# A change to a kernel

A Trainium2 kernel in Tile. Each change is traced through the code before it is run; then its result is given, and at the end why.

## The inputs

From the reference program:

~~~python
kernel_name = 'mk_recurrent_d1_jaxref_r8_8e566e'
~~~

The reference program's inputs, by name, type and shape:

~~~text
L0_attn_inputs: float32 [8, 512, 128]
L0_attn_W_qkv: float32 [128, 4096]
L0_attn_W_out: float32 [2048, 128]
L0_ffn_gate_w: float32 [128, 8]
L0_ffn_gate_b: float32 [8]
L0_ffn_w1: float32 [8, 128, 512]
L0_ffn_b1: float32 [8, 512]
L0_ffn_w2: float32 [8, 512, 128]
L0_ffn_b2: float32 [8, 128]
~~~

## The kernel

This version passes the check below. Lines that stand in the diff are not repeated here, as marked.

~~~python
# ... lines 1 to 5 stand in the diff
from concourse import mybir
# ... lines 7 to 12 stand in the diff
AX = mybir.AxisListType
PSUM = bass.MemoryType.PSUM
DRAM = bass.MemoryType.DRAM
B, S, D = 8, 512, 128
NH, HD = 32, 64
NPAIR = NH // 2
E, FF = 8, 512
NT = B * S // 128
WSC = 64.0
# ... lines 22 to 212 stand in the diff
    nc.vector.memset(zer, 0.0)
    NB = 3
# ... lines 215 to 244 stand in the diff
        if r == 1:
            t1 = wk.tile([128, 2, 2, 512], F16, tag="t1", name=f"t1_{t}", bufs=3)
            t2 = t2s[(t // 2) % NB]
            for j in range(2):
                h = slice(64 * j, 64 * j + 64)
                dma(t1[0:64, :, j, :], qh[h])
                dma(t1[64:128, :, j, :], qh[h])
            for j in range(2):
                h = slice(64 * j, 64 * j + 64)
                dma(t2[0:64, :, j, :], ql[h])
            for a in range(2):
                st["q", t - 1 + a] = (t1[:, a], t2[:, a])
# ... lines 257 to 266 stand in the diff
        kb = kbs[(t // 2) % NB]
        for j in range(2):
            h = slice(64 * j, 64 * j + 64)
            dma(ka[0:64, j, :], kh[h])
            dma(ka[64:128, j, :], kl[h])
            dma(kb[0:64, j, :], kh[h])
        for j in range(2):
            st["k", t + j] = (ka[:, j, :], kb[:, j, :])
# ... lines 275 to 281 stand in the diff
        v = st["vt"]
# ... lines 283 to 293 stand in the diff
            return []
# ... lines 295 to 305 stand in the diff
        t1, _ = st["q", t]
        ka, _ = st["k", t]
        if ("m", t) not in st:
            st["m", t] = wk.tile([128, 8], F32, tag="m", name=f"m{t}")
        m = st["m", t]
        ps = ps_ms.tile([128, 512], F32, tag="ms", name=f"mx{t}_{fill}")
        o = 0
        regs = []
        for j, i in fill:
            n = 128 * (i + 1)
            nc.tensor.matmul(ps[:, o : o + n], t1[:, j, 128 * i : 128 * i + 128], ka[:, 0:n],
                             start=True, stop=True)
            regs.append((j, i, o, n))
            o += n
        for j, i, o, n in regs:
            scr = wk.tile([128, 512], BF16, tag="scr", name=f"scr{t}_{j}_{i}")
            nc.vector.tensor_tensor_reduce(
                scr[:, 0:n], ps[:, o : o + n], tab[:, 2 * (p % 2) + j, 512 - n : 512],
                1.0, -3.0e38, ALU.add, ALU.max, m[:, 4 * j + i : 4 * j + i + 1])
    def max_pieces(t):
        if not 0 <= t < NTT:
            return []
        r = [lambda f=f: max_fill(t, f) for f in FILLS]
        def fin():
            mr = wk.tile([128, 8], F16, tag="mr", name=f"mr{t}")
            nc.vector.scalar_tensor_tensor(mr, st.pop(("m", t)), -1.0 / CM, nsq[:, t % 2, :],
                                           ALU.mult, ALU.add)
            st["mr", t] = mr
        r.append(fin)
        return r
    def mrow(t):
        if not 0 <= t < NTT:
            return
        ps = ps_ms.tile([8, 128], F16, tag="ms", name=f"mt{t}")
        nc.tensor.transpose(ps, st.pop(("mr", t)), id16)
        ms = wk.tile([8, 128], F16, tag="mT", name=f"mT{t}")
        nc.scalar.copy(ms, ps)
        dma(st["q", t][1][64:65].rearrange("o j c -> o (j c)"), ms)
    OFF = [384, 0, 1024, 896]
    def sc_mm(ps, t, j, kt, q0, n):
        t1, t2 = st["q", t]
        ka, kb = st["k", t]
        ks = slice(128 * kt, 128 * kt + 128)
        nc.tensor.matmul(ps, ka[:, ks], t1[:, j, q0 : q0 + n], start=True, stop=False)
        nc.tensor.matmul(ps, kb[:, ks], t2[:, j, q0 : q0 + n], start=False, stop=True)
    def exp(t, o, ps):
# ... lines 352 to 358 stand in the diff
        for a, kt in enumerate(kts):
            for j in range(2):
                sc_mm(ps[:, a, j, :], t, j, kt, 128 * kt, 128)
        f = ps.rearrange("p a j q -> p (a j) q")
        nc.vector.tensor_tensor(f, f, dmask.rearrange("p (o q) -> p o q", o=1).to_broadcast([128, 4, 128]),
                                ALU.min)
        if u == 0:
            o = P[:, :, 0:768].rearrange("p j (a c) -> p a j c", c=384)[:, :, :, 0:128]
        else:
            o = P[:, :, 896:1152].rearrange("p j (a c) -> p a j c", c=128)
        exp(t, o, ps)
    def sc_off(t, kt, js):
        P = st["P", t]
        n = 384 - 128 * kt
        ps = ps_sc.tile([128, len(js), n], F32, tag="sc", name=f"sco{t}_{kt}_{js[0]}")
        for a, j in enumerate(js):
            sc_mm(ps[:, a, :], t, j, kt, 128 * kt + 128, n)
        exp(t, P[:, js[0] : js[-1] + 1, OFF[kt] + 128 : OFF[kt] + 128 + n], ps)
    def presum(t):
        P = st["P", t]
        s = wk.tile([128, 2, 384], F32, tag="S", name=f"S{t}")
        a = OFF[0] + 128
        nc.gpsimd.tensor_add(s, P[:, :, a : a + 384], P[:, :, OFF[1] : OFF[1] + 384])
        nc.gpsimd.tensor_add(s[:, :, 128:384], s[:, :, 128:384], P[:, :, OFF[2] : OFF[2] + 256])
        nc.gpsimd.tensor_add(s[:, :, 256:384], s[:, :, 256:384], P[:, :, OFF[3] : OFF[3] + 128])
        st["S", t] = s
    def sc_pieces(t):
        if not 0 <= t < NTT:
            return []
        return [
            lambda: sc_diag(t, 0),
            lambda: sc_diag(t, 1),
            lambda: sc_off(t, 0, [0]),
            lambda: sc_off(t, 0, [1]),
            lambda: sc_off(t, 1, [0, 1]),
            lambda: (sc_off(t, 2, [0, 1]), presum(t)),
        ]
    def av_kt(t, kt):
        if kt == 0:
            st["av", t] = ps_av.tile([128, 512], F32, tag="av", name=f"av{t}")
        ps, P, v = st["av", t], st["P", t], st["v", t]
        n = 512 - 128 * kt
        for j in range(2):
            nc.tensor.matmul(ps[64 * j : 64 * j + 64, 128 * kt : 512], v[:, kt, :],
                             P[:, j, OFF[kt] : OFF[kt] + n], start=kt == 0, stop=kt == 3,
                             skip_group_check=True)
        if kt == 3:
            o = wk.tile([128, 512], F32, tag="O", name=f"O{t}", bufs=6)
            nc.scalar.copy(o, ps)
            st["O", t] = o
    def den(t):
        P, s = st.pop(("P", t)), st.pop(("S", t))
        ps = ps_ms.tile([128, 256], F32, tag="ms", name=f"den{t}")
        a = OFF[0]
        for j in range(2):
            nc.tensor.matmul(ps[64 * j : 64 * j + 32, 0:128], ones32, P[:, j, a : a + 128], start=True, stop=True,
                             skip_group_check=True)
        for j in range(2):
            nc.tensor.matmul(ps[64 * j : 64 * j + 32, 128:256], ones32, s[:, j, 0:128], start=True, stop=True,
                             skip_group_check=True)
# ... lines 419 to 425 stand in the diff
            r = wk.tile([128, 16], F32, tag="R", name=f"R{t}", bufs=3)
            dma(r, d[0:128:32].rearrange("p a f -> p (a f)"))
            st["R", t // 2] = r
    def av_pieces(t):
        if not 0 <= t < NTT:
            return []
        return [lambda kt=kt: av_kt(t, kt) for kt in range(4)] + [lambda: den(t)]
    def recip(g):
        if not 0 <= g < NTT // 2:
            return
        r = st.pop(("R", g))
        nc.vector.reciprocal(r, r)
        d2 = dr.tile([128, 16], F32, tag="d2", name=f"d2_{g}")
        dma(d2, r)
        rb = wk.tile([128, 2, 512], F32, tag="RB", name=f"RB{g}")
        f = d2.rearrange("(j h a b) f -> j a h (b f)", j=2, h=2, a=2)
        for j in range(2):
            for a in range(2):
                dma(rb[64 * j : 64 * j + 64, a, :].rearrange("p (h c) -> p h c", h=2),
                    f[j : j + 1, a].to_broadcast([64, 2, 256]))
        for a in range(2):
            st["RB", 2 * g + a] = rb[:, a, :]
    def normalise(t):
        if not 0 <= t < NTT:
            return
        o = st["O", t]
        nc.gpsimd.tensor_mul(o, o, st.pop(("RB", t)))
    def outproj(t):
        if not 0 <= t < NTT:
            return
        b, p = divmod(t, NPAIR)
        o = st.pop(("O", t))
        if p == 0:
# ... lines 459 to 489 stand in the diff
        for k in (("q", t), ("k", t), ("v", t - 1)):
            st.pop(k, None)
def _consts():
    f16, f32 = np.float16, np.float32
    c = np.arange(512)
    p = np.arange(128)
    tab = np.zeros((128, 4, 512), f32)
    rel = (c[None, :] - 384 - p[:, None]).astype(np.float64)
    us = [U0 * 2.0 ** (-(n + 1) / 4.0) for n in range(4)]
    for n in range(4):
        tab[:, n, :] = np.where(rel <= 0, us[n] * rel, -BIG)
    kq = p[:, None] <= p[None, :]
    dmask = np.where(kq, BIG, -BIG).astype(f32)
    kext = np.zeros((64, 2, 512), f16)
    for r in range(2):
        parts = []
        for j in range(2):
            v = us[2 * r + j] * c
            l3 = []
            for _ in range(3):
                h = v.astype(f16)
                l3.append(h)
                v = v - h.astype(np.float64)
            parts.append(l3)
        kext[0, r] = CM
        for n in range(3):
            for j in range(2):
                kext[1 + 2 * n + j, r] = parts[j][n]
    qext = np.zeros((64, 2, 512), f16)
    for n in range(3):
        for j in range(2):
            qext[1 + 2 * n + j, j] = 1.0
    nsq = np.zeros((128, 2, 8), f32)
    for r in range(2):
        for j in range(2):
# ... lines 525 to 539 stand in the diff
    for n, a in arrs:
        feed["in_" + n] = a
        args.append(nc.dram_tensor("in_" + n, a.shape, mybir.dt.from_np(a.dtype), kind="ExternalInput").ap())
    args.append(nc.dram_tensor("out_0", (B, S, D), F32, kind="ExternalOutput").ap())
    with tile.TileContext(nc) as tc:
        moe_attention(tc, *args)
    r = run_bass_kernel_spmd(nc, [feed], core_ids=[0])
    return r.results[0]["out_0"]
~~~

## The check

Each version is built for the chip and then run in the instruction-level simulator with its race detector on. The run must end, and the outputs must be finite and agree with the reference within bounds. A version can fail by a data race, a semaphore race, a deadlock, NaN or inf, wrong values, a read of memory that it has not written, or a refusal by the build. The simulator fills memory that was never written with NaN and refuses most reads of bytes that still belong to an earlier tile. Tile gives a tile its slot at its first write; tiles of one tag take their slots in the order in which the code first writes them, while other ready work may be reordered; a deadlock over slots is found when the kernel is built.

## Change 1, to the kernel above

~~~diff
--- before.py
+++ after.py
@@ -1,5 +1,6 @@
 import math
 from contextlib import ExitStack
+import ml_dtypes
 import numpy as np
 import concourse.bass as bass
 import concourse.tile as tile
@@ -7,6 +8,7 @@
 from concourse._compat import with_exitstack
 F32 = mybir.dt.float32
 F16 = mybir.dt.float16
+I32 = mybir.dt.int32
 BF16 = mybir.dt.bfloat16
 AF = mybir.ActivationFunctionType
 ALU = mybir.AluOpType
@@ -22,191 +24,122 @@
 U0 = 16.0
 CM = 16384.0
 BIG = 1.0e30
+TS = 256
+NTL = (2 * B * S + E * (TS - 1)) // TS
+NSLOT = NTL * TS
+NTH = B * S // TS
+SUB = TS // 128
 @with_exitstack
 def moe_attention(
     ctx: ExitStack,
     tc: tile.TileContext,
     x_d, wqkv_d, wout_d, gw_d, gb_d, w1_d, b1_d, w2_d, b2_d,
-    id_d, tab_d, dmask_d, kext_d, qext_d, nsq_d, iota_d,
+    id_d, tab_d, dmask_d, kext_d, qext_d, nsq_d, iota_d, up_d, thr_d, tau_d, par_d,
     out_d,
 ):
     nc = tc.nc
     cp = ctx.enter_context(tc.tile_pool(name="const", bufs=1))
-    def const(shape, dt, name):
-        return cp.tile(shape, dt, tag=name, name=name)
-    xf = x_d.rearrange("b (i p) d -> p (b i) d", p=128)
-    of = out_d.rearrange("b (i p) d -> p b i d", p=128)
-    ident = const([128, 128], F32, "ident")
-    nc.sync.dma_start(ident, id_d)
-    xTh = const([128, B * S], F16, "xTh")
-    xTl = const([128, B * S], F16, "xTl")
-    g_all = const([128, NT, D], F32, "g_all")
-    wqh = const([128, 4096], F16, "wqh")
-    wql = const([128, 4096], F16, "wql")
-    with tc.tile_pool(name="m1", bufs=1) as m1, tc.tile_pool(name="m2", bufs=2) as m2, \
-            tc.tile_pool(name="m3", bufs=3) as m3, \
-            tc.tile_pool(name="mps", bufs=4, space=PSUM) as mps, \
-            tc.tile_pool(name="mpo", bufs=2, space=PSUM) as mpo:
-        x_all = m1.tile([128, NT, D], F32, tag="x_all", name="x_all")
-        for c in range(8):
-            nc.sync.dma_start(x_all[:, 4 * c : 4 * c + 4, :], xf[:, 4 * c : 4 * c + 4, :])
-        gw = m1.tile([128, E], F32, tag="gw", name="gw")
-        nc.sync.dma_start(gw, gw_d)
-        gb = m1.tile([128, E], F32, tag="gb", name="gb")
-        nc.sync.dma_start(gb, gb_d.rearrange("(o e) -> o e", o=1).to_broadcast([128, E]))
-        iota = m1.tile([128, NT, E], F32, tag="iota", name="iota")
-        nc.sync.dma_start(iota, iota_d)
-        b1T = m1.tile([128, E, 4], F32, tag="b1T", name="b1T")
-        nc.sync.dma_start(b1T, b1_d.rearrange("e p c -> p e c"))
-        b2f = m1.tile([1, E, D], F32, tag="b2f", name="b2f")
-        nc.sync.dma_start(b2f, b2_d.rearrange("(o e) d -> o e d", o=1))
-        w1h = m1.tile([128, E, FF], F16, tag="w1h", name="w1h")
-        w1l = m1.tile([128, E, FF], F16, tag="w1l", name="w1l")
-        w2h = m1.tile([128, E, 4, D], F16, tag="w2h", name="w2h")
-        w2l = m1.tile([128, E, 4, D], F16, tag="w2l", name="w2l")
-        def load_split(h, l, src, nm):
-            st = m2.tile([128, 512], F32, tag="wst", name=nm, bufs=4)
-            nc.sync.dma_start(st, src)
-            nc.scalar.activation(h, st, AF.Copy, scale=WSC)
-            nc.vector.scalar_tensor_tensor(l, st, WSC, h, ALU.mult, ALU.subtract)
-        mv = m1.tile([128, NT, 2], F32, tag="mv", name="mv")
-        for n in range(NT):
-            st6 = m3.tile([128, 6], F32, tag="st6", name=f"st6_{n}")
-            nc.vector.bn_stats(st6, x_all[:, n, :])
-            nc.vector.bn_aggr(mv[:, n, :], st6)
-        eps = m1.tile([128, 1], F32, tag="eps", name="eps")
-        nc.vector.memset(eps, 1e-5)
-        rstd = m1.tile([128, NT], F32, tag="rstd", name="rstd")
-        nc.scalar.activation(rstd, mv[:, :, 1], AF.Sqrt, bias=eps)
-        nc.vector.reciprocal(rstd, rstd)
-        gwh = m1.tile([128, E], F16, tag="gwh", name="gwh")
-        gwl = m1.tile([128, E], F16, tag="gwl", name="gwl")
-        nc.vector.tensor_scalar(gwh, gw, WSC, None, ALU.mult)
-        nc.vector.scalar_tensor_tensor(gwl, gw, WSC, gwh, ALU.mult, ALU.subtract)
-        lg = m1.tile([128, NT, E], F32, tag="lg", name="lg")
-        for b in range(B):
-            pt = mps.tile([128, 512], F32, tag="mp", name=f"pt{b}")
-            for i in range(4):
-                n = 4 * b + i
-                xn = m3.tile([128, D], F32, tag="xn", name=f"xn{n}")
-                nc.vector.tensor_scalar(xn, x_all[:, n, :], mv[:, n, 0:1], rstd[:, n : n + 1],
-                                        ALU.subtract, ALU.mult)
-                nc.tensor.transpose(pt[:, 128 * i : 128 * i + 128], xn, ident)
-            c = slice(512 * b, 512 * b + 512)
-            nc.scalar.activation(xTh[:, c], pt, AF.Copy)
-            nc.vector.tensor_tensor(xTl[:, c], pt, xTh[:, c], ALU.subtract)
-            pg = mpo.tile([128, 4, E], F32, tag="po", name=f"pg{b}")
-            for i in range(4):
-                t = slice(512 * b + 128 * i, 512 * b + 128 * i + 128)
-                nc.tensor.matmul(pg[:, i, :], xTh[:, t], gwh, start=True, stop=False)
-                nc.tensor.matmul(pg[:, i, :], xTh[:, t], gwl, start=False, stop=False)
-                nc.tensor.matmul(pg[:, i, :], xTl[:, t], gwh, start=False, stop=True)
-            nc.vector.scalar_tensor_tensor(
-                lg[:, 4 * b : 4 * b + 4, :], pg, 1.0 / WSC,
-                gb.rearrange("p (o e) -> p o e", o=1).to_broadcast([128, 4, E]),
-                ALU.mult, ALU.add)
-            e = b
-            load_split(w1h[:, e, :], w1l[:, e, :], w1_d[e], f"w1s{e}")
-            load_split(w2h[:, e], w2l[:, e],
-                       w2_d[e].rearrange("(c p) d -> p c d", p=128), f"w2s{e}")
-        def m1t(nm, w=E):
-            return m1.tile([128, NT, w], F32, tag=nm, name=nm)
-        def bc(a):
-            return a.to_broadcast([128, NT, E])
-        mx = [m1t("mx0", 1), m1t("mx1", 1)]
-        oh = [m1t("oh0"), m1t("oh1")]
-        cand, idx = m1t("cand"), m1t("idx", 1)
-        cur = lg
-        for r in range(2):
-            nc.vector.tensor_reduce(mx[r], cur, AX.X, ALU.max)
-            nc.vector.tensor_tensor(cand, cur, bc(mx[r]), ALU.not_equal)
-            nc.vector.scalar_tensor_tensor(cand, cand, 8.0, iota, ALU.mult, ALU.add)
-            nc.vector.tensor_reduce(idx, cand, AX.X, ALU.min)
-            nc.vector.tensor_tensor(oh[r], iota, bc(idx), ALU.is_equal)
-            if r == 0:
-                cur = m1t("cur")
-                nc.vector.scalar_tensor_tensor(cur, oh[0], -BIG, lg, ALU.mult, ALU.add)
-        e2 = m1t("e2", 1)
-        nc.vector.tensor_sub(e2, mx[1], mx[0])
-        nc.scalar.activation(e2, e2, AF.Exp)
-        wt1 = m1t("wt1", 1)
-        nc.vector.tensor_scalar(wt1, e2, 1.0, None, ALU.add)
-        nc.vector.reciprocal(wt1, wt1)
-        nc.vector.tensor_mul(e2, e2, wt1)
-        comb = m1t("comb")
-        nc.vector.tensor_tensor(oh[0], oh[0], bc(wt1), ALU.mult)
-        nc.vector.tensor_tensor(oh[1], oh[1], bc(e2), ALU.mult)
-        nc.vector.tensor_add(comb, oh[0], oh[1])
-        b2h = m1.tile([1, E, D], F16, tag="b2h", name="b2h")
-        b2l = m1.tile([1, E, D], F16, tag="b2l", name="b2l")
-        nc.vector.tensor_scalar(b2h, b2f, WSC, None, ALU.mult)
-        nc.vector.scalar_tensor_tensor(b2l, b2f, WSC, b2h, ALU.mult, ALU.subtract)
-        one1 = m1.tile([1, 128], F16, tag="one1", name="one1")
-        nc.vector.memset(one1, 1.0)
-        nc.vector.tensor_scalar(comb, comb, 1.0 / WSC, None, ALU.mult)
-        def layer1(b, e):
-            c = slice(512 * b, 512 * b + 512)
-            hh = m2.tile([128, 4, 512], F16, tag="hh", name=f"hh{b}_{e}")
-            hl = m2.tile([128, 4, 512], F16, tag="hl", name=f"hl{b}_{e}")
-            for f in range(4):
-                fs = slice(128 * f, 128 * f + 128)
-                ph = mps.tile([128, 512], F32, tag="mp", name=f"ph{b}_{e}_{f}")
-                nc.tensor.matmul(ph, w1h[:, e, fs], xTh[:, c], start=True, stop=False)
-                nc.tensor.matmul(ph, w1h[:, e, fs], xTl[:, c], start=False, stop=False)
-                nc.tensor.matmul(ph, w1l[:, e, fs], xTh[:, c], start=False, stop=True)
-                h32 = m3.tile([128, 512], F32, tag="h32", name=f"h32{b}_{e}_{f}")
-                nc.scalar.activation(h32, ph, AF.Gelu, bias=b1T[:, e, f : f + 1], scale=1.0 / WSC)
-                nc.gpsimd.tensor_copy(hh[:, f, :], h32)
-                nc.vector.tensor_sub(hl[:, f, :], h32, hh[:, f, :])
-            return hh, hl
-        def layer2(b, e, hh, hl):
-            po = mpo.tile([128, 4, D], F32, tag="po", name=f"po{b}_{e}")
-            for i in range(4):
-                t = slice(128 * i, 128 * i + 128)
-                nc.tensor.matmul(po[:, i, :], one1, b2h[:, e, :], start=True, stop=False)
-                nc.tensor.matmul(po[:, i, :], one1, b2l[:, e, :], start=False, stop=False)
-                for f in range(4):
-                    nc.tensor.matmul(po[:, i, :], hh[:, f, t], w2h[:, e, f, :], start=False, stop=False)
-                    nc.tensor.matmul(po[:, i, :], hh[:, f, t], w2l[:, e, f, :], start=False, stop=False)
-                    nc.tensor.matmul(po[:, i, :], hl[:, f, t], w2h[:, e, f, :], start=False, stop=f == 3)
-            for i in range(4):
-                n = 4 * b + i
-                if e == 0:
-                    nc.vector.tensor_scalar(g_all[:, n, :], po[:, i, :], comb[:, n, e : e + 1], None, ALU.mult)
-                else:
-                    nc.vector.scalar_tensor_tensor(g_all[:, n, :], po[:, i, :], comb[:, n, e : e + 1],
-                                                   g_all[:, n, :], ALU.mult, ALU.add)
-        pend = None
-        for b in range(B):
-            for e in range(E):
-                r = layer1(b, e)
-                if pend is not None:
-                    layer2(*pend)
-                pend = (b, e, *r)
-                if b == 1:
-                    load_split(wqh[:, 512 * e : 512 * e + 512], wql[:, 512 * e : 512 * e + 512],
-                               wqkv_d[:, 512 * e : 512 * e + 512], f"wqs{e}")
-        layer2(*pend)
-        for b in range(B):
-            nc.scalar.activation(g_all[:, 4 * b : 4 * b + 4, :], g_all[:, 4 * b : 4 * b + 4, :], AF.Silu)
-    ap = ctx.enter_context(tc.tile_pool(name="ap", bufs=1))
     wk = ctx.enter_context(tc.tile_pool(name="wk", bufs=2))
     dr = ctx.enter_context(tc.tile_pool(name="dr", bufs=4, space=DRAM))
+    dc = ctx.enter_context(tc.tile_pool(name="dc", bufs=1, space=DRAM))
     ps_sc = ctx.enter_context(tc.tile_pool(name="ps_sc", bufs=3, space=PSUM))
     ps_ms = ctx.enter_context(tc.tile_pool(name="ps_ms", bufs=3, space=PSUM))
     ps_av = ctx.enter_context(tc.tile_pool(name="ps_av", bufs=1, space=PSUM))
     ps_out = ctx.enter_context(tc.tile_pool(name="ps_out", bufs=1, space=PSUM))
+    def dma(o, i):
+        nc.sync.dma_start(o, i)
     def acon(shape, dt, name, src=None):
-        t = ap.tile(shape, dt, tag=name, name=name)
+        t = cp.tile(shape, dt, tag=name, name=name)
         if src is not None:
-            nc.sync.dma_start(t, src)
+            dma(t, src)
         return t
-    tab = acon([128, 4, 512], F32, "tab", tab_d)
+    NTT = B * NPAIR
+    st = {}
+    xf = x_d.rearrange("b (i p) d -> p (b i) d", p=128)
+    of = out_d.rearrange("b (i p) d -> p b i d", p=128)
+    def load_x(b):
+        t = wk.tile([128, 4, D], F32, tag="xg", name=f"x{b}")
+        dma(t, xf[:, 4 * b : 4 * b + 4, :])
+        return t
+    x0 = load_x(0)
+    ident = acon([128, 128], F32, "ident", id_d)
+    wqh = acon([128, 4096], F16, "wqh")
+    wql = acon([128, 4096], F16, "wql")
+    def wst(src, nm):
+        t = wk.tile([128, 512], F32, tag="wst", name=nm)
+        dma(t, src)
+        return t
+    def split(h, l, t):
+        nc.scalar.activation(h, t, AF.Copy, scale=WSC)
+        nc.vector.scalar_tensor_tensor(l, t, WSC, h, ALU.mult, ALU.subtract)
+    def w_chunk(c):
+        cs = slice(512 * c, 512 * c + 512)
+        split(wqh[:, cs], wql[:, cs], wst(wqkv_d[:, cs], f"wq{c}"))
+    w_first = [(c, wst(wqkv_d[:, 512 * c : 512 * c + 512], f"wq{c}")) for c in (4, 0)]
+    gw = acon([128, E], F32, "gw", gw_d)
+    gb = acon([128, E], F32, "gb", gb_d.rearrange("(o e) -> o e", o=1).to_broadcast([128, E]))
+    id16 = acon([128, 128], F16, "id16")
+    nc.vector.tensor_copy(id16, ident)
+    eps = acon([128, 1], F32, "eps")
+    nc.vector.memset(eps, 1e-5)
+    mv = acon([128, NT, 2], F32, "mv")
+    rstd = acon([128, NT], F32, "rstd")
+    lg = acon([128, NT, E], F32, "lg")
+    xts = {}
+    xn_dr = dc.tile([B, 128, 4, 2 * D], F16, tag="xn_dr", name="xn_dr")
+    gwh = acon([128, E], F16, "gwh")
+    gwl = acon([128, E], F16, "gwl")
+    def stats(b, x):
+        for i in range(4):
+            n = 4 * b + i
+            s6 = wk.tile([128, 6], F32, tag="s6", name=f"s6_{n}")
+            nc.vector.bn_stats(s6, x[:, i, :])
+            nc.vector.bn_aggr(mv[:, n, :], s6)
+    def rst(n0, n1):
+        nc.scalar.activation(rstd[:, n0:n1], mv[:, n0:n1, 1], AF.Sqrt, bias=eps)
+        nc.vector.reciprocal(rstd[:, n0:n1], rstd[:, n0:n1])
+    def x_t(b, xr, tag):
+        ps = ps_ms.tile([128, 2, 512], F16, tag="ms", name=f"p{tag}{b}")
+        for a in range(2):
+            for i in range(4):
+                nc.tensor.transpose(ps[:, a, 128 * i : 128 * i + 128], xr[:, i, D * a : D * a + D], id16)
+        xt = wk.tile([128, 2, 512], F16, tag=tag, name=f"{tag}{b}", bufs=2 if tag == "xT" else 1)
+        nc.scalar.copy(xt, ps)
+        xts[b] = xt
+        return xt
+    def relay(b):
+        xr = wk.tile([128, 4, 2 * D], F16, tag="xr", name=f"xrr{b}", bufs=1)
+        dma(xr, xn_dr[b])
+        x_t(b, xr, "xT")
+    def ln(b, x):
+        xr = wk.tile([128, 4, 2 * D], F16, tag="xr", name=f"xr{b}", bufs=1)
+        for i in range(4):
+            n = 4 * b + i
+            nc.vector.tensor_scalar(x[:, i, :], x[:, i, :], mv[:, n, 0:1], rstd[:, n : n + 1],
+                                    ALU.subtract, ALU.mult)
+        nc.scalar.copy(xr[:, :, 0:D], x)
+        nc.vector.tensor_sub(xr[:, :, D : 2 * D], x, xr[:, :, 0:D])
+        dma(xn_dr[b], xr)
+        xt = x_t(b, xr, "xT" if b == 0 else "xTg")
+        pg = ps_ms.tile([128, 4, E], F32, tag="ms", name=f"pg{b}")
+        for i in range(4):
+            t = slice(128 * i, 128 * i + 128)
+            nc.tensor.matmul(pg[:, i, :], xt[:, 0, t], gwh, start=True, stop=False)
+            nc.tensor.matmul(pg[:, i, :], xt[:, 0, t], gwl, start=False, stop=False)
+            nc.tensor.matmul(pg[:, i, :], xt[:, 1, t], gwh, start=False, stop=True)
+        nc.vector.scalar_tensor_tensor(
+            lg[:, 4 * b : 4 * b + 4, :], pg, 1.0 / WSC,
+            gb.rearrange("p (o e) -> p o e", o=1).to_broadcast([128, 4, E]), ALU.mult, ALU.add)
+    nc.vector.tensor_scalar(gwh, gw, WSC, None, ALU.mult)
+    nc.vector.scalar_tensor_tensor(gwl, gw, WSC, gwh, ALU.mult, ALU.subtract)
+    stats(0, x0)
+    rst(0, 4)
+    ln(0, x0)
+    for c, t in w_first:
+        split(wqh[:, 512 * c : 512 * c + 512], wql[:, 512 * c : 512 * c + 512], t)
+    tab = acon([128, 4, 512], BF16, "tab", tab_d)
     dmask = acon([128, 128], F32, "dmask", dmask_d)
     nsq = acon([128, 2, 8], F32, "nsq", nsq_d)
-    wo = acon([128, NPAIR, D], F32, "wo", wout_d.rearrange("(p k) d -> k p d", k=128))
-    id16 = acon([128, 128], F16, "id16")
-    nc.vector.tensor_copy(id16, ident)
     ones32 = acon([128, 32], F32, "ones32")
     nc.vector.memset(ones32, 1.0)
     zer = acon([128, 512], F16, "zer")
@@ -215,30 +148,259 @@
     kbs, t2s = [], []
     for i in range(NB):
         kb = acon([128, 2, 512], F16, f"kb{i}")
-        nc.sync.dma_start(kb[64:128], kext_d)
+        dma(kb[64:128], kext_d)
         kbs.append(kb)
     for i in range(NB):
         t2 = acon([128, 2, 2, 512], F16, f"t2_{i}")
         for a in range(2):
-            nc.sync.dma_start(t2[64:128, a], qext_d)
+            dma(t2[64:128, a], qext_d)
         t2s.append(t2)
-    NTT = B * NPAIR
-    st = {}
-    def dma(o, i):
-        nc.sync.dma_start(o, i)
-    def proj(ps, w, c):
-        nc.tensor.matmul(ps, wqh[:, w], xTh[:, c], start=True, stop=False)
-        nc.tensor.matmul(ps, wqh[:, w], xTl[:, c], start=False, stop=False)
-        nc.tensor.matmul(ps, wql[:, w], xTh[:, c], start=False, stop=True)
+    wo = acon([128, NPAIR, D], F32, "wo", wout_d.rearrange("(p k) d -> k p d", k=128))
+    iota = acon([128, NT, E], F32, "iota", iota_d)
+    up = acon([128, 256], F16, "up", up_d)
+    thr = acon([128, NTH], F32, "thr", thr_d)
+    tau = acon([128, NTL], F32, "tau", tau_d)
+    par = acon([16, 2], F32, "par", par_d)
+    b1s = acon([8, 512], F32, "b1s", b1_d)
+    b2f = acon([16, D], F32, "b2f")
+    dma(b2f[0:8], b2_d)
+    dma(b2f[8:16], b2_d)
+    b2s = acon([16, D], F16, "b2s")
+    wd_dr = dc.tile([E, 128, 2048], F16, tag="wd", name="wd_dr")
+    xs_dr = dc.tile([NSLOT, 2 * D], F16, tag="xs", name="xs_dr")
+    ys_dr = dc.tile([NSLOT, D], F32, tag="ys", name="ys_dr")
+    def zero_fill(i):
+        v = xs_dr.rearrange("(n p) c -> p n c", p=128)
+        nt = NSLOT // 128
+        n0 = 13 * i
+        n1 = min(nt, n0 + 13)
+        if n0 < nt:
+            dma(v[:, n0:n1, :], zer[:, 0:256].rearrange("p (o c) -> p o c", o=1).to_broadcast([128, n1 - n0, 256]))
+    def w_expert(e, k):
+        t = wk.tile([128, 512], F32, tag="wst", name=f"we{e}_{k}")
+        if k == 0:
+            dma(t, w1_d[e])
+        else:
+            dma(t.rearrange("p (c d) -> p c d", c=4), w2_d[e].rearrange("(c p) d -> p c d", p=128))
+        o = wk.tile([128, 1024], F16, tag="weo", name=f"weo{e}_{k}", bufs=1)
+        split(o[:, 0:512], o[:, 512:1024], t)
+        dma(wd_dr[e][:, 1024 * k : 1024 * k + 1024], o)
+    def rt(nm, w=E, n=NT):
+        return cp.tile([128, n, w], F32, tag=nm, name=nm)
+    def bc(a):
+        return a.to_broadcast([128, NT, E])
+    wts = [rt("wt0", 1), rt("wt1", 1)]
+    slots = [cp.tile([128, NT], I32, tag=f"sl{r}", name=f"sl{r}") for r in range(2)]
+    te_i = cp.tile([1, NTL], I32, tag="te_i", name="te_i")
+    sel = cp.tile([16, NTL], F16, tag="sel", name="sel")
+    b1t = cp.tile([128, 4, NTL], F32, tag="b1t", name="b1t")
+    def route():
+        def tmp(nm, tag):
+            return wk.tile([128, NT, E], F32, tag=tag, name=nm)
+        mx = [rt("mx0", 1), rt("mx1", 1)]
+        oh = [tmp("oh0", "hh"), tmp("oh1", "hh")]
+        cand, cur2, idx = tmp("cand", "hl"), tmp("cur2", "hl"), rt("idx", 1)
+        def top(r, cur):
+            nc.vector.tensor_reduce(mx[r], cur, AX.X, ALU.max)
+            nc.vector.tensor_tensor(cand, cur, bc(mx[r]), ALU.not_equal)
+            nc.vector.scalar_tensor_tensor(cand, cand, 8.0, iota, ALU.mult, ALU.add)
+            nc.vector.tensor_reduce(idx, cand, AX.X, ALU.min)
+            nc.vector.tensor_tensor(oh[r], iota, bc(idx), ALU.is_equal)
+        top(0, lg)
+        yield
+        nc.vector.scalar_tensor_tensor(cur2, oh[0], -BIG, lg, ALU.mult, ALU.add)
+        top(1, cur2)
+        cnt = wk.tile([128, NT * E], F16, tag="cnt", name="cnt", bufs=1)
+        nc.vector.tensor_tensor(cnt, oh[0].rearrange("p n e -> p (n e)"), oh[1].rearrange("p n e -> p (n e)"), ALU.add)
+        e2 = rt("e2", 1)
+        nc.vector.tensor_sub(e2, mx[1], mx[0])
+        nc.scalar.activation(e2, e2, AF.Exp)
+        yield
+        nc.vector.tensor_scalar(wts[0], e2, 1.0, None, ALU.add)
+        nc.vector.reciprocal(wts[0], wts[0])
+        nc.vector.tensor_mul(wts[1], e2, wts[0])
+        ps = ps_ms.tile([128, 2, 256], F32, tag="ms", name="rank")
+        nc.tensor.matmul(ps[:, 0, :], up[:, 0:128], cnt, start=True, stop=True)
+        nc.tensor.matmul(ps[:, 1, :], up[:, 128:256], cnt, start=True, stop=True)
+        rank, tot = tmp("rank", "h32"), tmp("tot", "h32")
+        nc.vector.tensor_copy(rank.rearrange("p n e -> p (n e)"), ps[:, 0, :])
+        nc.vector.tensor_copy(tot.rearrange("p n e -> p (n e)"), ps[:, 1, :])
+        nc.vector.tensor_sub(rank, rank, tot)
+        yield
+        bufs_ = [tot, cand]
+        k = 1
+        while k < NT:
+            u, v = bufs_
+            nc.vector.tensor_copy(v[:, 0:k, :], u[:, 0:k, :])
+            nc.vector.tensor_add(v[:, k:NT, :], u[:, k:NT, :], u[:, 0 : NT - k, :])
+            bufs_ = [v, u]
+            k *= 2
+        incl = bufs_[0]
+        nc.vector.tensor_add(rank, rank, incl)
+        yield
+        gt = rt("gt", NTH, E)
+        nc.vector.tensor_tensor(gt, incl[:, NT - 1, :].rearrange("p (e o) -> p e o", o=1).to_broadcast([128, E, NTH]),
+                                thr.rearrange("p (o m) -> p o m", o=1).to_broadcast([128, E, NTH]), ALU.is_gt)
+        ta, tb = rt("ta", E, 1), rt("tb", E, 1)
+        te0 = rt("te0", E, 1)
+        nc.vector.tensor_reduce(te0.rearrange("p o e -> p e o"), gt, AX.X, ALU.add)
+        nc.vector.tensor_copy(ta, te0)
+        bufs_ = [ta, tb]
+        k = 1
+        while k < E:
+            u, v = bufs_
+            nc.vector.tensor_copy(v[:, :, 0:k], u[:, :, 0:k])
+            nc.vector.tensor_add(v[:, :, k:E], u[:, :, k:E], u[:, :, 0 : E - k])
+            bufs_ = [v, u]
+            k *= 2
+        ends, base = bufs_
+        nc.vector.tensor_sub(base, ends, te0)
+        nc.vector.tensor_scalar(base, base, float(TS), None, ALU.mult)
+        nc.vector.tensor_tensor(rank, rank, base.to_broadcast([128, NT, E]), ALU.add)
+        for r in range(2):
+            nc.vector.tensor_mul(oh[r], oh[r], rank)
+            nc.vector.tensor_reduce(idx, oh[r], AX.X, ALU.add)
+            nc.vector.tensor_copy(slots[r], idx.rearrange("p n o -> p (n o)"))
+        yield
+        ge = rt("ge", E - 1, NTL)
+        nc.vector.tensor_tensor(ge, tau.rearrange("p (t o) -> p t o", o=1).to_broadcast([128, NTL, E - 1]),
+                                ends[:, :, 0 : E - 1].to_broadcast([128, NTL, E - 1]), ALU.is_ge)
+        tef = rt("tef", 1, NTL)
+        nc.vector.tensor_reduce(tef, ge, AX.X, ALU.add)
+        tff = tef.rearrange("p t o -> p (t o)")
+        nc.vector.tensor_copy(te_i, tff[0:1])
+        sel32 = cp.tile([16, NTL], F32, tag="sel32", name="sel32")
+        nc.vector.tensor_scalar(sel32, tff[0:16], par[:, 0:1], None, ALU.is_equal)
+        nc.vector.tensor_copy(sel, sel32)
+        pb = ps_ms.tile([128, 4, NTL], F32, tag="ms", name="pb1")
+        for f in range(4):
+            nc.tensor.matmul(pb[:, f, :], b1s[:, 128 * f : 128 * f + 128], sel32[0:8], start=True, stop=True)
+        nc.scalar.copy(b1t, pb)
+        bh = cp.tile([16, D], F16, tag="b2h", name="b2h")
+        nc.vector.tensor_scalar(bh, b2f, WSC, None, ALU.mult)
+        nc.vector.tensor_scalar(b2f, b2f, WSC, None, ALU.mult)
+        bl = cp.tile([16, D], F32, tag="b2l", name="b2l")
+        nc.vector.scalar_tensor_tensor(bl, bh, par[:, 1:2], b2f, ALU.mult, ALU.subtract)
+        nc.vector.tensor_scalar(b2s, bl, -1.0, None, ALU.mult)
+        yield
+    def scatter(n):
+        b, i = divmod(n, 4)
+        t = wk.tile([128, 2 * D], F16, tag="xsc", name=f"xsc{n}")
+        dma(t, xn_dr[b][:, i, :])
+        for r in range(2):
+            nc.gpsimd.indirect_dma_start(
+                out=xs_dr[:, :], out_offset=bass.IndirectOffsetOnAxis(ap=slots[r][:, n : n + 1], axis=0),
+                in_=t, in_offset=None, bounds_check=NSLOT - 1, oob_is_err=False)
+            if r == 0:
+                yield
+    def moe_load(k):
+        _, vals = nc.values_load_multi_w_load_instructions(
+            te_i[0:1, k : k + 1], engines=[mybir.EngineType.SP], min_val=0, max_val=E - 1,
+            skip_runtime_bounds_check_because="a sum of seven zeros and ones")
+        w = wk.tile([128, 2048], F16, tag="mw", name=f"mw{k}")
+        dma(w, wd_dr[bass.ds(vals[0], 1)].rearrange("o p c -> (o p) c"))
+        x = wk.tile([128, SUB, 2 * D], F16, tag="mx", name=f"mx{k}")
+        dma(x, xs_dr[TS * k : TS * k + TS].rearrange("(i p) c -> p i c", p=128))
+        st["mw", k], st["mx", k] = w, x
+    def moe_tr(k):
+        x = st.pop(("mx", k))
+        ps = ps_ms.tile([128, 2, TS], F16, tag="ms", name=f"mtr{k}")
+        for a in range(2):
+            for i in range(SUB):
+                nc.tensor.transpose(ps[:, a, 128 * i : 128 * i + 128], x[:, i, D * a : D * a + D], id16)
+        t = wk.tile([128, 2, TS], F16, tag="mxT", name=f"mxT{k}")
+        nc.vector.tensor_copy(t, ps)
+        st["mxT", k] = t
+    FPB = 512 // TS
+    def moe_l1(k, g):
+        w, x = st["mw", k], st["mxT", k]
+        if g == 0:
+            st["hh", k] = wk.tile([128, 4, TS], F16, tag="hh", name=f"hh{k}")
+            st["hl", k] = wk.tile([128, 4, TS], F16, tag="hl", name=f"hl{k}")
+        hh, hl = st["hh", k], st["hl", k]
+        ps = ps_sc.tile([128, FPB, TS], F32, tag="sc", name=f"mh{k}_{g}")
+        h32 = wk.tile([128, FPB, TS], F32, tag="h32", name=f"h32{k}_{g}")
+        for a in range(FPB):
+            f = FPB * g + a
+            wh, wl = w[:, 128 * f : 128 * f + 128], w[:, 512 + 128 * f : 640 + 128 * f]
+            nc.tensor.matmul(ps[:, a, :], wh, x[:, 0, :], start=True, stop=False)
+            nc.tensor.matmul(ps[:, a, :], wh, x[:, 1, :], start=False, stop=False)
+            nc.tensor.matmul(ps[:, a, :], wl, x[:, 0, :], start=False, stop=True)
+        for a in range(FPB):
+            f = FPB * g + a
+            nc.scalar.activation(h32[:, a, :], ps[:, a, :], AF.Gelu, bias=b1t[:, f, k : k + 1], scale=1.0 / WSC)
+        fs = slice(FPB * g, FPB * g + FPB)
+        nc.gpsimd.tensor_copy(hh[:, fs, :], h32)
+        nc.vector.tensor_sub(hl[:, fs, :], h32, hh[:, fs, :])
+    def moe_l2(k):
+        w, hh, hl = st.pop(("mw", k)), st.pop(("hh", k)), st.pop(("hl", k))
+        st.pop(("mxT", k))
+        ps = ps_ms.tile([128, SUB, D], F32, tag="ms", name=f"my{k}")
+        for i in range(SUB):
+            t = slice(128 * i, 128 * i + 128)
+            nc.tensor.matmul(ps[:, i, :], sel[:, k : k + 1].to_broadcast([16, 128]), b2s, start=True, stop=False)
+            for f in range(4):
+                wh, wl = w[:, 1024 + 128 * f : 1152 + 128 * f], w[:, 1536 + 128 * f : 1664 + 128 * f]
+                nc.tensor.matmul(ps[:, i, :], hh[:, f, t], wh, start=False, stop=False)
+                nc.tensor.matmul(ps[:, i, :], hh[:, f, t], wl, start=False, stop=False)
+                nc.tensor.matmul(ps[:, i, :], hl[:, f, t], wh, start=False, stop=f == 3)
+        y = wk.tile([128, SUB, D], F32, tag="my", name=f"my{k}")
+        nc.scalar.activation(y, ps, AF.Copy, scale=1.0 / WSC)
+        dma(ys_dr[TS * k : TS * k + TS].rearrange("(i p) d -> p i d", p=128), y)
+    def moe():
+        for k in range(-2, NTL + 1):
+            if 0 <= k + 2 < NTL:
+                moe_load(k + 2)
+            if 0 <= k + 1 < NTL:
+                moe_tr(k + 1)
+            if 0 <= k < NTL:
+                for g in range(4 // FPB):
+                    moe_l1(k, g)
+            if 0 <= k - 1 < NTL:
+                moe_l2(k - 1)
+    def gather(b):
+        y = [wk.tile([128, 4, D], F32, tag=f"gy{r}", name=f"gy{b}_{r}", bufs=1) for r in range(2)]
+        for i in range(4):
+            n = 4 * b + i
+            for r in range(2):
+                nc.gpsimd.indirect_dma_start(
+                    out=y[r][:, i, :], out_offset=None, in_=ys_dr[:, :],
+                    in_offset=bass.IndirectOffsetOnAxis(ap=slots[r][:, n : n + 1], axis=0),
+                    bounds_check=NSLOT - 1, oob_is_err=False)
+                yield
+        g = wk.tile([128, 4, D], F32, tag="g", name=f"g{b}")
+        for i in range(4):
+            n = 4 * b + i
+            nc.vector.tensor_scalar(g[:, i, :], y[0][:, i, :], wts[0][:, n, :], None, ALU.mult)
+            nc.vector.scalar_tensor_tensor(g[:, i, :], y[1][:, i, :], wts[1][:, n, :], g[:, i, :], ALU.mult, ALU.add)
+        e = y[0]
+        nc.vector.tensor_scalar(e, g, -80.0, None, ALU.max)
+        nc.scalar.activation(e, e, AF.Exp, scale=-1.0)
+        yield
+        nc.vector.tensor_scalar(e, e, 1.0, None, ALU.add)
+        nc.vector.reciprocal(e, e)
+        nc.vector.tensor_mul(g, g, e)
+        st["g", b] = g
+        yield
+    def final(b):
+        s, g = st.pop(("s", b)), st.pop(("g", b))
+        x = load_x(b)
+        nc.gpsimd.tensor_mul(s, s, g)
+        nc.gpsimd.tensor_add(s, s, x)
+        dma(of[:, b], s)
+    def proj(ps, w, b):
+        nc.tensor.matmul(ps, wqh[:, w], xts[b][:, 0, :], start=True, stop=False)
+        nc.tensor.matmul(ps, wqh[:, w], xts[b][:, 1, :], start=False, stop=False)
+        nc.tensor.matmul(ps, wql[:, w], xts[b][:, 0, :], start=False, stop=True)
     def q_proj(t):
         b, p = divmod(t, NPAIR)
         r = t % 2
         ps = ps_ms.tile([128, 512], F32, tag="ms", name=f"q{t}")
-        proj(ps, slice(128 * p, 128 * p + 128), slice(512 * b, 512 * b + 512))
+        proj(ps, slice(128 * p, 128 * p + 128), b)
         sc = 2.0 ** (p // 2 - 1) / WSC
         if r == 0:
-            st["qh"] = wk.tile([128, 2, 512], F16, tag="qh", name=f"qh{t}")
-            st["ql"] = wk.tile([128, 2, 512], F16, tag="ql", name=f"ql{t}")
+            st["qh"] = wk.tile([128, 2, 512], F16, tag="qh", bufs=1, name=f"qh{t}")
+            st["ql"] = wk.tile([128, 2, 512], F16, tag="ql", bufs=1, name=f"ql{t}")
         qh, ql = st["qh"], st["ql"]
         nc.scalar.activation(qh[:, r, :], ps, AF.Copy, scale=sc)
         nc.vector.scalar_tensor_tensor(ql[:, r, :], ps, sc, qh[:, r, :], ALU.mult, ALU.subtract)
@@ -257,10 +419,10 @@
     def k_proj(t):
         b, p = divmod(t, NPAIR)
         ps = ps_ms.tile([128, 512], F32, tag="ms", name=f"k{t}")
-        proj(ps, slice(2048 + 64 * p, 2048 + 64 * p + 128), slice(512 * b, 512 * b + 512))
+        proj(ps, slice(2048 + 64 * p, 2048 + 64 * p + 128), b)
         sc = 4.0 / WSC
-        kh = wk.tile([128, 512], F16, tag="kh", name=f"kh{t}")
-        kl = wk.tile([128, 512], F16, tag="kl", name=f"kl{t}")
+        kh = wk.tile([128, 512], F16, tag="kh", bufs=1, name=f"kh{t}")
+        kl = wk.tile([128, 512], F16, tag="kl", bufs=1, name=f"kl{t}")
         nc.scalar.activation(kh, ps, AF.Copy, scale=sc)
         nc.vector.scalar_tensor_tensor(kl, ps, sc, kh, ALU.mult, ALU.subtract)
         ka = wk.tile([128, 2, 512], F16, tag="ka", name=f"ka{t}", bufs=3)
@@ -275,7 +437,7 @@
     def v_proj(t, hf):
         b, p = divmod(t, NPAIR)
         if hf == 0:
-            v = wk.tile([128, 4, 256], F32, tag="v", name=f"v{t}", bufs=3)
+            v = wk.tile([128, 4, 256], F32, tag="v", name=f"v{t}")
             for j in range(4):
                 st["v", t + j] = v[:, :, 64 * j : 64 * j + 64]
             st["vt"] = v
@@ -283,11 +445,11 @@
         w = slice(3072 + 64 * p, 3072 + 64 * p + 256)
         ps = ps_ms.tile([128, 2, 256], F32, tag="ms", name=f"v{t}_{hf}")
         for i in range(2):
-            o = 512 * b + 128 * (2 * hf + i)
+            o = 128 * (2 * hf + i)
             c = slice(o, o + 128)
-            nc.tensor.matmul(ps[:, i, :], xTh[:, c], wqh[:, w], start=True, stop=False)
-            nc.tensor.matmul(ps[:, i, :], xTh[:, c], wql[:, w], start=False, stop=False)
-            nc.tensor.matmul(ps[:, i, :], xTl[:, c], wqh[:, w], start=False, stop=True)
+            nc.tensor.matmul(ps[:, i, :], xts[b][:, 0, c], wqh[:, w], start=True, stop=False)
+            nc.tensor.matmul(ps[:, i, :], xts[b][:, 0, c], wql[:, w], start=False, stop=False)
+            nc.tensor.matmul(ps[:, i, :], xts[b][:, 1, c], wqh[:, w], start=False, stop=True)
         nc.scalar.activation(v[:, 2 * hf : 2 * hf + 2, :], ps, AF.Copy, scale=1.0 / WSC)
     def proj_pieces(t):
         if not 0 <= t < NTT:
@@ -295,11 +457,11 @@
         r = [lambda: q_proj(t)]
         if t % 2 == 1:
             r.append(lambda: k_proj(t - 1))
-        elif t % 4 == 0:
-            r.append(lambda: v_proj(t, 0))
-        else:
-            r.append(lambda: v_proj(t - 2, 1))
         return r
+    def v_pieces(t):
+        if not 0 <= t < NTT or t % 2:
+            return []
+        return [lambda: v_proj(t, 0)] if t % 4 == 0 else [lambda: v_proj(t - 2, 1)]
     FILLS = [[(0, 3)], [(1, 3)], [(0, 0), (0, 2)], [(1, 0), (1, 2)], [(0, 1), (1, 1)]]
     def max_fill(t, fill):
         p = t % NPAIR
@@ -352,7 +514,7 @@
         nc.scalar.activation(o, ps, AF.Exp, scale=1.0 / (U0 * 2.0 ** ((t % NPAIR) // 2)))
     def sc_diag(t, u):
         if u == 0:
-            st["P", t] = wk.tile([128, 2, 1280], F32, tag="P", name=f"P{t}", bufs=3)
+            st["P", t] = wk.tile([128, 2, 1280], F32, tag="P", name=f"P{t}")
         P = st["P", t]
         ps = ps_sc.tile([128, 2, 2, 128], F32, tag="sc", name=f"scd{t}_{u}")
         kts = [1, 0] if u == 0 else [3, 2]
@@ -419,7 +581,7 @@
             nc.tensor.matmul(ps[64 * j + 32 : 64 * j + 64, :], ones32, s[:, j, 128:384], start=True, stop=True,
                              skip_group_check=True)
         if t % 2 == 0:
-            st["D"] = wk.tile([128, 2, 256], F32, tag="D", name=f"D{t}")
+            st["D"] = wk.tile([128, 2, 256], F32, tag="D", name=f"D{t}", bufs=1)
         d = st["D"]
         nc.scalar.copy(d[:, t % 2, :], ps)
         if t % 2 == 1:
@@ -459,31 +621,68 @@
             ps = ps_out.tile([128, 4, D], F32, tag="out", name=f"out{b}")
             nc.tensor.matmul(ps, zer[:, 0:128], zer, start=True, stop=False, skip_group_check=True)
             st["out"] = ps
-            xg = wk.tile([128, 4, D], F32, tag="xg", name=f"xg{b}")
-            dma(xg, xf[:, 4 * b : 4 * b + 4, :])
-            st["xg"] = xg
         ps = st["out"]
         for i in range(4):
             nc.tensor.matmul(ps[:, i, :], o[:, 128 * i : 128 * i + 128], wo[:, p, :], start=False,
                              stop=p == NPAIR - 1, skip_group_check=True)
         if p == NPAIR - 1:
-            y = wk.tile([128, 4, D], F32, tag="y", name=f"y{b}")
-            nc.vector.tensor_mul(y, ps, g_all[:, 4 * b : 4 * b + 4, :])
-            nc.vector.tensor_add(y, y, st["xg"])
-            dma(of[:, b], y)
-    ORDER = "SMSQSMASAMSQASAMAMM"
+            s = wk.tile([128, 4, D], F32, tag="s", name=f"s{b}", bufs=4)
+            nc.scalar.copy(s, ps)
+            st["s", b] = s
+    ORDER = "SMSQSMASAMSQASVMAMM"
+    side = {}
+    def at(t, f):
+        side.setdefault(t, []).append(f)
+    for t, c in ((-4, 6), (-3, 1), (-1, 2), (0, 5), (1, 7), (3, 3)):
+        at(t, lambda c=c: w_chunk(c))
+    for b in range(1, B):
+        at(b - 5, lambda b=b: stats(b, load_x(b)))
+    at(4, lambda: rst(4, NT))
+    for b in range(1, B):
+        at(4 + b, lambda b=b: ln(b, load_x(b)))
+    for b in range(1, B):
+        at(16 * b - 3 if b == 1 else 16 * b - 6, lambda b=b: relay(b))
+    for i in range(8):
+        at(5 + i, lambda i=i: zero_fill(i))
+    T_R = 12
+    r_it = route()
+    for i in range(6):
+        at(T_R + i, lambda: next(r_it))
+    for e in range(E):
+        for k in range(2):
+            at(T_R + 4 + 2 * e + k, lambda e=e, k=k: w_expert(e, k))
+    T_S = T_R + 6
+    for n in range(NT):
+        s_it = scatter(n)
+        at(T_S + n, lambda it=s_it: next(it, None))
+        at(T_S + n, lambda it=s_it: next(it, None))
+    T_M = T_S + NT + 1
+    at(T_M, moe)
+    fin_at = {}
+    for b in range(B):
+        g_it = gather(b)
+        t0 = max(T_M + 1 + 5 * b, 16 * b + 12)
+        for i in range(5):
+            at(t0 + i, lambda it=g_it: next(it, None))
+            at(t0 + i, lambda it=g_it: next(it, None))
+        fin_at[b] = max(t0 + 5, 16 * b + 15 + 6)
+    for b in range(B):
+        at(fin_at[b], lambda b=b: final(b))
     for t in range(-5, NTT + 6):
         mrow(t + 1)
         if t % 2 == 1:
             recip((t - 3) // 2)
         normalise(t - 4)
-        s_, m_, a_, q_ = sc_pieces(t), max_pieces(t + 2), av_pieces(t - 1), proj_pieces(t + 5)
+        x_ = side.get(t, [])
+        s_, m_, a_, q_, v_ = sc_pieces(t), max_pieces(t + 2), av_pieces(t - 1), proj_pieces(t + 5), v_pieces(t + 3)
         def pop(l):
             if l:
                 l.pop(0)()
-        for c in ORDER:
-            pop({"S": s_, "M": m_, "A": a_, "Q": q_}[c])
-        for l in (s_, m_, a_, q_):
+        for n, c in enumerate(ORDER):
+            pop({"S": s_, "M": m_, "A": a_, "Q": q_, "V": v_}[c])
+            if n in (4, 12):
+                pop(x_)
+        for l in (s_, m_, a_, q_, v_, x_):
             while l:
                 pop(l)
         outproj(t - 5)
@@ -525,15 +724,23 @@
             for i in range(4):
                 nsq[:, r, 4 * j + i] = -us[2 * r + j] * (128 * i + p) / CM
     iota = np.broadcast_to(np.arange(E, dtype=f32), (128, NT, E)).copy()
-    return [("id", np.eye(128, dtype=f32)), ("tab", tab), ("dmask", dmask), ("kext", kext),
-            ("qext", qext), ("nsq", nsq), ("iota", iota)]
+    up = np.zeros((128, 256), f16)
+    up[:, 0:128] = p[:, None] < p[None, :]
+    up[:, 128:256] = 1.0
+    thr = np.broadcast_to(TS * np.arange(NTH, dtype=f32), (128, NTH)).copy()
+    tau = np.broadcast_to(np.arange(NTL, dtype=f32), (128, NTL)).copy()
+    par = np.zeros((16, 2), f32)
+    par[:, 0] = np.arange(16) % 8
+    par[8:, 1] = 1.0
+    return [("id", np.eye(128, dtype=f32)), ("tab", tab.astype(ml_dtypes.bfloat16)), ("dmask", dmask), ("kext", kext),
+            ("qext", qext), ("nsq", nsq), ("iota", iota),
+            ("up", up), ("thr", thr), ("tau", tau), ("par", par)]
 def kernel(**inputs):
     import concourse.bacc as bacc
     from concourse.bass_utils import run_bass_kernel_spmd
     names = ["attn_inputs", "attn_W_qkv", "attn_W_out", "ffn_gate_w", "ffn_gate_b",
              "ffn_w1", "ffn_b1", "ffn_w2", "ffn_b2"]
     arrs = [(n, np.ascontiguousarray(inputs["L0_" + n])) for n in names]
-    arrs[6] = ("ffn_b1", np.ascontiguousarray(arrs[6][1].reshape(E, 4, 128).transpose(0, 2, 1)))
     arrs += _consts()
     nc = bacc.Bacc("TRN2", target_bir_lowering=False, num_devices=1)
     feed, args = {}, []
~~~

### Trace

1. The diff in order.
 - Imports and constants: adds ml_dtypes, I32, TS=256, NTL, NSLOT, NTH=16, SUB=2.
 - The dense MoE prologue, its pools and `g_all` go. `wk`, `dr` and the PSUM pools open first, and DRAM pool `dc` is new.
 - New x path: `load_x`, `stats`, `rst`, `x_t`, `relay` and `ln`, with tags xg, s6, xr (bufs=1), xT (bufs=2), xTg (bufs=1) and PSUM tag ms. `xts[b]` replaces `xTh`/`xTl`.
 - `tab` becomes BF16.
 - New DRAM tiles xn_dr, wd, xs and ys; new `zero_fill`, `w_expert`, `route`, `scatter`, `moe_*`, `gather` and `final`.
 - Buffer counts fall for qh, ql, kh, kl, v, P and D. V pieces move to `v_pieces(t + 3)`.
 - `outproj` stores `s`. A `side` schedule with `at(t, f)` is added. Host constants up, thr, tau and par are added, and the b1 transpose is removed.

2. Constants. NTL = (8192 + 8*255)//256 = 10232//256 = 39, so NSLOT = 9984 and there are 78 blocks of 128 rows. `zero_fill` i=0 covers 0..12, i=5 covers 65..77, and i=6 and 7 skip. The sum of ceil(c/256) over eight experts is at most 39, and sixteen thresholds cover an expert with 4096 rows. Indices stay in range.

3. PSUM. ps_sc 3 + ps_ms 3 + ps_av 1 + ps_out 1 = 8 banks. The largest new tile, `[128, 2, 512]` F16, is 2048 bytes, one bank. Groups in `pg`, `my` and `mh` run one after another within a bank, so one group's start cannot cut into an open one.

4. SBUF in bytes per partition.
 - Constants: wqh+wql 16384, kb 6144, t2 12288, wo 8192, tab 4096, b1s 2048, lg and iota 2048, zer 1024, and the rest about 8.3 KB, making about 60512.
 - `wk`, first part: xg 4096, wst 4096, xT 4096, xTg, xr and weo 6144, hh, hl and h32 12288, mw 8192, mx, mxT and my 6144, xsc 1024, cnt 512, gy 4096, g 4096. That is about 54848 with s6.
 - `wk`, second part: qh and ql 4096, t1 12288, kh and kl 2048, ka 6144, v 8192, scr 2048, P 20480, S 6144, O 12288, D 2048, RB 8192, s 8192, and m, mr, mT, R about 832. `wk` comes to about 147840.
 - The sum is about 208352. The Trainium skill's SBUF page gives 224 KiB less 16 KiB of descriptor scratch, 212992 bytes. It fits with about 4.6 KB left.

5. Operand legality. GpSimd's compute works on SBUF tiles (h32, o, s, x and P among them), never PSUM. Transposes write F16 into F16 PSUM tiles. `tensor_tensor_reduce` takes one PSUM input and the BF16 `tab` from SBUF. BF16 rounding changes only the row-max estimate, about 13 in 6800, which becomes under 1 after the 1/16 exponent scale and cancels in the softmax. For b2, rows 0..7 yield the high part and rows 8..15 the residue, selected by `par`; all are written before use.

6. Does `mw` with bufs=2 lock up? In `moe`, `moe_load(2)` comes at k=0 and needs mw0, last read by `moe_l2(0)` at k=1. That l2 needs mw0, hh0 and its place in tag ms after mtr2. mtr2 needs mx2, which needs only mx0 read by `moe_tr(0)`. The DMA of mx2 may be ordered ahead of the waiting mw2 write, being another tag. No cycle through mw.

7. The `xts` readers and writers. `x_t` ends in `xts[b] = xt`. `ln(0)` uses tag xT; `ln(b)` for b≥1 uses `"xTg"`, bufs=1. The schedule is `at(4 + b, ... ln(b, load_x(b)))`, so ln(1) at t=5, ln(2) at t=6, up to ln(7) at t=11. The replacement tile comes from `relay`: `at(16 * b - 3 if b == 1 else 16 * b - 6, ...)`, so relay(1) at t=13, relay(2) at t=26, relay(7) at t=106.

8. When is `xts[b]` first read by projections? `proj_pieces(t + 5)` at t=11 calls `q_proj(16)`, and 16 // NPAIR = 1, so b=1. For b=2, `q_proj(32)` is at t=27, after relay(2) at 26. For b=7, `q_proj(112)` is at t=107, after 106. For b=1 the relay is at 13, two trips late. So q_proj(16) at t=11, q_proj(17) and k_proj(16) at t=12 use the xTg1 tile made at t=5. At t=13, Q is at ORDER index 3 and the side pop follows index 4, so q_proj(18) reads xTg1 too.

9. Is xTg1 still a legal source then? xTg has one slot. xTg2's first write is `nc.scalar.copy(xt, ps)` in ln(2) at t=6, earlier in code than those reads. Tile's release of xTg1 waits on every accessor, the reads at t=11..13 included. So the xTg2 copy must wait for q_proj(16), q_proj(17), k_proj(16) and q_proj(18).

10. Can those projections be moved ahead of ln(2)'s copy? Each writes a tile of tag ms: `ps_ms.tile([128, 512], F32, tag="ms", name=f"q{t}")`. Tiles of one tag are first written in code order. In ln(2) the ms tiles are `pxTg2` and then `pg2`. `pxTg2` can be written by the transposes, and its slot is held until the copy. `pg2`'s first write is `nc.tensor.matmul(pg[:, i, :], xt[:, 0, t], gwh, ...)`, which reads xTg2 and so needs that copy. `q16` comes later in tag ms and may not be written before pg2.

11. The cycle: copy to xTg2 waits for release of xTg1; the release waits for q_proj(16); q_proj(16) waits for its turn in ms behind pg2; pg2 waits for the copy to xTg2. Three ms slots do not help, since the obstacle is the order and not the count. No reordering of other work cuts an edge.

12. Remaining places. xT2 at t=26 needs xT0, last used by batch 0's v pieces around t=11, so it closes. `s` with bufs=4 and the late `final` for batch 0 (T_M=51, fin_at[0]=57) hold s0..s2 at most, since s2 is at about t=52, so that closes. `xr` with one buffer is only ever used within its own function.

13. Weighing: the only failure found is the xTg/ms cycle, independent of timing and met while the kernel is built, before any value or race could be seen. The forecast is a deadlock over slots, reported by the build at ln(2).

Verdict before the run: it deadlocks (chance of passing: 10 in 100).

### Result

The version deadlocked.

~~~text
DeadlockException: Deadlock detected!
Tile out1_3850 (needed by I-3851, InstMatmult from kernel.py::622) is waiting for a slot of tag 'out' of pool 'ps_out' (bufs=1); all of that tag's slots are held by out0_1291.
Tile xTg2_1367 (needed by I-1368, InstTensorCopy from kernel.py::107) is waiting for a slot of tag 'xTg' of pool 'wk' (bufs=1); all of that tag's slots are held by xTg1_1198.
Tile P7_1485 (needed by I-1496, InstActivation from kernel.py::514) is waiting for a slot of tag 'P' of pool 'wk' (bufs=2); all of that tag's slots are held by P5_1139, P6_1303.
Tile sco7_0_1_1567 (needed by I-1568, InstMatmult from kernel.py::511) is waiting for a slot of tag 'sc' of pool 'ps_sc' (bufs=3); all of that tag's slots are held by scd7_0_1486, scd7_1_1502, sco7_0_0_1521.
Tile xr4_1693 (needed by I-1698, InstTensorCopy from kernel.py::120) is waiting for a slot of tag 'xr' of pool 'wk' (bufs=1); all of that tag's slots are held by xr3_1527.
Tile x6_2035 (needed by I-2036, InstDMACopy from kernel.py::50) is waiting for a slot of tag 'xg' of pool 'wk' (bufs=2); all of that tag's slots are held by x4_1691, x5_1868.
Tile xsc2_3652 (needed by I-3653, InstDMACopy from kernel.py::50) is waiting for a slot of tag 'xsc' of pool 'wk' (bufs=2); all of that tag's slots are held by xsc0_3353, xsc1_3493.
If the tiles on a line above must be live at the same time, raise bufs= for their tag or give some of them another tag.
  line 751, in kernel: with tile.TileContext(nc) as tc:
~~~

## Trying a fix

Steps 8 to 11 found this fault: `xTg2_1367`, needed by I-1368, waits for `xTg1_1198`, which projections from trip 11 still read. The `b == 1` exception delays `relay(1)` to trip 13. It must precede `q_proj(16)`; rescheduling avoids another buffer. The other waits likely follow.

~~~diff
--- before.py
+++ after.py
@@ -642,5 +642,5 @@
         at(4 + b, lambda b=b: ln(b, load_x(b)))
     for b in range(1, B):
-        at(16 * b - 3 if b == 1 else 16 * b - 6, lambda b=b: relay(b))
+        at(16 * b - 6, lambda b=b: relay(b))
     for i in range(8):
         at(5 + i, lambda i=i: zero_fill(i))
~~~

`relay(1)` now runs at trip 10, after `ln(1)` and before `q_proj(16)` at trip 11. Only each `ln`'s gate matmuls read its `xTg` tile, so the cycle opens. `xT1` takes the free second slot beside `xT0`, and `xrr1` falls between `xr6` and `xr7`, whose uses close in order. No memory is added. The remaining risk is a hidden fault in the routed path, chiefly the register-indexed weight loads and indirect transfers, which the failed build never let run. Chance of passing: 77 in 100.

The patched version passed the check.

The run confirms that moving `relay(1)` to trip 10 removes the deadlock, and that the weight loads and indirect transfers named as risks pass the check; the patched version was not run on a chip. The patch cures the fault. It gives up only the later start of batch 1's relay, so `xT1` holds its slot three trips earlier. The other batches already used `16 * b - 6`, and need no mending.

## Why change 1 failed

The deciding rule is the stated Tile rule that tiles of one tag are first written in code order. A tile therefore may not wait for a slot whose last readers write outputs that stand, in another tag, behind work that needs that same tile. Before the change, projections and gate matmuls read `xTh` and `xTl`, which stayed resident in the constant pool, so neither had a slot to win back.

On a chip. The build stops while the instructions are being ordered, so no program exists and nothing reaches a chip.

The trace in hindsight. Steps 7 to 11 decided it: schedule, first reader, single slot, then the "ms" order through `pg2`.

One number is false. Step 5 says "about 13 in 6800"; the largest unmasked entry in magnitude is 13.45*511, about 6875, where BF16 spacing is 32, so the bound on the rounding is 16, and the entry 13.45*503, about 6767, is moved by about 15.5. The step's "under 1" after the 1/16 scale still holds.

Step 6 rested on a guess ("may be ordered ahead"). The patched version keeps that code and passes, which settles it at the build, along with the fit that step 4 forecast and the `xT` and `s` slots of step 12.

To carry over. When a tile is still read after the place in the code where the next tile to take its slot is first written, check whether such a reader's output shares an ordered tag with earlier work that needs that next tile. Where another tile is meant to replace the first, compare the replacement's trip with the first reader's.
